# A change to a kernel

A Trainium2 kernel in raw Bass. Each change is traced through the code before it is run; then its result is given, and at the end why.

## The inputs

From the reference program:

~~~python
kernel_name = 'mk_adj_preln_d1_adj_r2_d31cf9'
_drawn_inputs = setup_inputs
def setup_inputs(seed: int=0):
    np.random.seed(seed)
    _w = jnp.asarray
    def _rec_inputs():
        import jax
        import jax.numpy as jnp
        _gk = jax.random.key(seed)
        x = 7.22e-05 + 1 * jax.random.normal(jax.random.fold_in(_gk, 1), (32, 256, 512), jnp.float32)
        _w = (1.0 + jnp.arange(256, dtype=jnp.float32)) ** (-0.5)
        _w = _w / _w.mean()
        _pij = jnp.clip(0.03125 * _w[:, None] * _w[None, :], 0.0, 1.0)
        _a = jax.random.uniform(jax.random.fold_in(_gk, 2), (32, 256, 256)) < _pij
        _a = jnp.logical_or(_a, jnp.swapaxes(_a, -1, -2))
        _a = jnp.logical_or(_a, jnp.eye(256, dtype=bool))
        _af = _a.astype(jnp.float32)
        _af = _af * jax.random.uniform(jax.random.fold_in(_gk, 3), (32, 256, 256), jnp.float32, 0.05, 4.42607)
        adj = _af
        return (x, adj)
    x, adj = _rec_inputs()
    def _L0_gnn_setup():
        import jax, jax.numpy as jnp
        import numpy as np
        NUM_HEADS = 16
        key = jax.random.key(seed)
        ks = jax.random.split(key, 7)
        B, N, D = (16, 256, 512)
        return {'x': jax.random.normal(ks[0], (B, N, D), dtype=jnp.float32), 'spatial_encoding': jax.random.normal(ks[1], (B, N, N), dtype=jnp.float32), 'edge_encoding': jax.random.normal(ks[2], (B, N, N), dtype=jnp.float32), 'Wq': jax.random.normal(ks[3], (D, D), dtype=jnp.float32) * D ** (-0.5), 'Wk': jax.random.normal(ks[4], (D, D), dtype=jnp.float32) * D ** (-0.5), 'Wv': jax.random.normal(ks[5], (D, D), dtype=jnp.float32) * D ** (-0.5), 'Wo': jax.random.normal(ks[6], (D, D), dtype=jnp.float32) * D ** (-0.5)}
    _L0_gnn_all = _L0_gnn_setup()
    _L0_gnn_in = {k: v for k, v in _L0_gnn_all.items() if k in ('Wq', 'Wk', 'Wv', 'Wo')}
    del _L0_gnn_all
    return {'x': x, 'adj': adj, 'L0_gnn_Wq': _L0_gnn_in['Wq'], 'L0_gnn_Wk': _L0_gnn_in['Wk'], 'L0_gnn_Wv': _L0_gnn_in['Wv'], 'L0_gnn_Wo': _L0_gnn_in['Wo']}
def setup_inputs(seed=0):
    import zlib
    import numpy as np
    out = dict(_drawn_inputs(seed))
    spreads = {}
    factors = {'L0_gnn_Wq': 2.92, 'L0_gnn_Wk': 2.868}
    for name, (base, spread) in spreads.items():
        noise = np.random.default_rng([zlib.crc32(name.encode()), seed]).standard_normal(out[name].shape)
        drawn = base * np.exp(spread * noise) if base else spread * noise
        out[name] = jnp.asarray(drawn.astype(out[name].dtype))
    for name, factor in factors.items():
        out[name] = (out[name] * factor).astype(out[name].dtype)
    return out
~~~

## The kernel

This version passes the check below. Parts that the changes do not touch are left out, as marked.

~~~python
from contextlib import ExitStack
import concourse.bass as bass
from concourse import mybir
ALU = mybir.AluOpType
ACT = mybir.ActivationFunctionType
AX_X = mybir.AxisListType.X
F32 = mybir.dt.float32
F32R = mybir.dt.float32r
F16 = mybir.dt.float16
I32 = mybir.dt.int32
P = 128
HEADS = 16
EPS = 1e-5
GREATEST = 3.4e38
EXPONENT = 0x7F800000
LEAST_SCALE = 2.0 ** -100
W_TOP, SUM_TOP, H_TOP = 2.0 ** 14, 2.0 ** 15, 2.0 ** 9
PRODUCTS = {"qk": 24, "v": 12, "y": 12, "h": 4, "o": 4}
JOBS = {
# ... lines 20 to 49 stand in the diff
                if j[4] == PRODUCTS[j[0]]]
    return [(kind, n, d - 1) for kind, n, d, _, end in JOBS[HEADS - 1]
            if end == PRODUCTS[kind] and not (first and d < 1)]
def attention_block(nc, x, adj, wq, wk, wv, wo_t, out):
    B, N, D = x.shape
    NT = N // P
    KT = D // P
    HD = D // HEADS
    G = P // HD
    HALF = D // 2
    HH = HEADS // 2
# ... lines 61 to 63 left out
    QUADS = HEADS // 4
    UNTOP = 1.0 / (W_TOP * H_TOP)
    V_UNTOP = 1.0 / (2.0 * SUM_TOP)
    HALF_SCALE = 0.5 * float(D) ** -0.5
    STACKED = 16 * 3
# ... lines 69 to 72 left out
    with ExitStack() as ctx:
        def sb(name, shape, dt=F32):
            return ctx.enter_context(nc.sbuf_tensor(name, shape, dt))
        def psum(name):
            return ctx.enter_context(nc.psum_tensor(name, [P, 512], F32))
        def sem(name):
            return ctx.enter_context(nc.semaphore(name))
# ... lines 80 to 86 stand in the diff
        x_in = sb("x_in", [P, NT, D])
        x_res = sb("x_res", [P, NT, D])
        h = sb("h", [P, NT, D])
        y = sb("y", [P, NT, D])
# ... lines 91 to 103 left out
        mask = sb("mask", [P, 4 * NT])
        factor = sb("factor", [P, 4 * NT])
        o_raw = [sb(f"o_raw{i}", [P, 2, 2 * NT, VW - 1]) for i in range(2)]
        probs = [sb(f"probs{i}", [P, NT, N]) for i in range(2)]
# ... lines 108 to 118 stand in the diff
        var_eps = sb("var_eps", [P, NT])
        minus_mean = sb("minus_mean", [P, NT])
        minus_half = sb("minus_half", [P, NT])
        rstd = sb("rstd", [P, NT])
        ident = sb("ident", [P, P])
        s_ps = [psum(f"s_ps{i}") for i in range(3)]
        pT_ps = [psum(f"pT_ps{i}") for i in range(2)]
        o_ps = psum("o_ps")
        job_ps = [psum(f"job_ps{i}") for i in range(2)] + [s_ps[0], pT_ps[1]]
        turn_ps = [pT_ps, s_ps[0:2], [s_ps[2], o_ps]]
        TURN_BANKS = [0, 1, 2, 1, 0, 2]
        w_loaded = [[sem(f"w_loaded{i}_{half}") for half in range(2)] for i in range(3)]
        wo_loaded = [sem(f"wo_loaded{half}") for half in range(2)]
        w_extent, w_sum, w_scales = sem("w_extent"), sem("w_sum"), sem("w_scales")
        w_clamped, w_floored = sem("w_clamped"), sem("w_floored")
        first_scaled, w_scaled, w_turned = sem("first_scaled"), sem("w_scaled"), sem("w_turned")
        first_high, first_split = sem("first_high"), sem("first_split")
        w_high, w_split = sem("w_high"), sem("w_split")
        q_scales = sem("q_scales")
        wo_high, wo_split = sem("wo_high"), sem("wo_split")
        ident_zero, constants = sem("ident_zero"), sem("constants")
        x_loaded, adj_loaded, res_loaded = sem("x_loaded"), sem("adj_loaded"), sem("res_loaded")
        adj_copied = sem("adj_copied")
        stats_done, moments = sem("stats_done"), sem("moments")
        mean_turned, eps_added = sem("mean_turned"), sem("eps_added")
        rstd_ready, h_ready = sem("rstd_ready"), sem("h_ready")
        h_high, h_split = sem("h_high"), sem("h_split")
        h_turned = [sem(f"h_turned{t}") for t in range(NT)]
# ... lines 147 to 153 stand in the diff
        pT_ready, pT_high, pT_split = sem("pT_ready"), sem("pT_high"), sem("pT_split")
        pv_done, folded1 = sem("pv_done"), sem("folded1")
        folded2 = sem("folded2")
        some_ready, rcp_ready = sem("some_ready"), sem("rcp_ready")
        masked, factor_ready, o_ready = sem("masked"), sem("factor_ready"), sem("o_ready")
        o_added = sem("o_added")
        o_copied, y_ready = sem("o_copied"), sem("y_ready")
        last_turned, last_high, last_taken = sem("last_turned"), sem("last_high"), sem("last_taken")
        last_added, last_o, last_ended, last_y = sem("last_added"), sem("last_o"), sem("last_ended"), sem("last_y")
        stored = [sem(f"stored{i}") for i in range(NT)]
        went_on = {e: sem(f"went_on_{e}") for e in ("dve", "pool", "sp")}
        block = ctx.enter_context(nc.Block())
        def settled(engine, name):
            engine.sem_inc(went_on[name], 1)
        def weight_waits(engine, i, half):
            engine.wait_ge(w_split, TURNS.index((i, half)) - 1)
        def bank(kind, n, b):
            if kind == "h":
                return 1 - n
            if isinstance(b, int) and (kind, n, b) == ("y", 1, B - 1):
                return 1 - BANK[kind, n]
            if isinstance(b, int) and (kind, n, b) in OTHER_BANK:
                return 1 - BANK[kind, n]
            if isinstance(b, int) and (kind, n, b) == ("v", 0, 0):
                return 3
            return BANK[kind, n]
        def count(kind, n, b):
            return b * PER_BATCH[kind] + (n + 1)
        def head_no(b, hh):
            return b * HEADS + hh
        def stack_count(half, b):
            return b * (2 * STACKED) + STACKED * (half + 1)
        @block.sync
        def _(sp):
            def stack(half, b, first):
                sp.wait_ge(taken["qk"], count("qk", 2 * half + 1, b))
                settled(sp, "sp")
                if not first:
                    sp.wait_ge(scores_ready, head_no(b, 0) + (HH * (half + 1) - HEADS))
                    settled(sp, "sp")
                for j in range(G):
                    for r, pair in enumerate((slice(1, 3), slice(0, 3, 2), slice(1, 4, 2))):
                        sp.dma_start(qk_stack[HD * r:HD * (r + 1), half, j, :, :, :].bitcast(F32),
                                     qk_parts[HD * j:HD * (j + 1), half, pair, :, :].bitcast(F32)
# ... lines 198 to 203 stand in the diff
                    for r, pair in enumerate((slice(1, 3), slice(0, 3, 2), slice(1, 4, 2))):
                        sp.dma_start(qk_stack[HD * r:HD * (r + 1), 0, j, :, n, :].bitcast(F32),
                                     qk_parts[HD * j:HD * (j + 1), 0, pair, n, :].bitcast(F32)
                                     ).then_inc((stacked, late_stacked)[n][j], 16)
            def turn_tokens(b, t, odd, first):
                sp.wait_ge(h_split, (b - 1) * NT + (t + 1))
                settled(sp, "sp")
                if not first:
                    sp.wait_ge(ended["qk"], count("qk", 0, b - 1))
# ... lines 213 to 218 stand in the diff
                sp.dma_start(x_in[:, :, :], x_d[b]).then_inc(x_loaded, 16)
            def load_adj(b):
                sp.wait_ge(adj_copied, b)
                settled(sp, "sp")
                sp.dma_start(adj_in[:, :, :], adj_d[b]).then_inc(adj_loaded, 16)
            sp.dma_start(x_in[:, :, :], x_d[0]).then_inc(x_loaded, 16)
# ... lines 225 to 228 left out
            sp.dma_start(adj_in[:, :, :], adj_d[0]).then_inc(adj_loaded, 16)
            load_tokens(1)
            for half in range(2):
                sp.dma_start(wo_in[half][:, :, :],
                             wo_t.rearrange("(k p) n -> p k n", p=P)[:, 2 * half:2 * half + 2, :]
                             ).then_inc(wo_loaded[half], 16)
            sp.dma_start(x_res[:, :, :], x_d[0]).then_inc(res_loaded, 16)
# ... lines 236 to 239 left out
            def body(b, odd, first, last):
# ... lines 241 to 243 left out
                if not (first or last):
                    turn_tokens(b + 1, 1, 1 - odd, False)
                if not (first or last):
                    load_adj(b + 1)
# ... lines 248 to 262 stand in the diff
                sp.dma_start(out_d[b, :, t, :], y[:, t, :]).then_inc(stored[t], 16)
            body(0, 0, True, False)
            with sp.Fori(1, B - 3, 2) as b:
# ... lines 266 to 270 left out
            for t in range(NT):
                sp.wait_ge(last_y, t + 1)
                sp.dma_start(out_d[B - 1, :, t, :], y[:, t, :]).then_inc(stored[t], 16)
            for t in range(NT):
                sp.wait_ge(stored[t], 16 * B)
        @block.tensor
        def _(pe):
            last_in = {}
            def begin(kind, n, d, b):
                i = bank(kind, n, b + d)
                if i in last_in:
                    was, m, e = last_in[i]
                    pe.wait_ge(taken[was], count(was, m, b + e))
                last_in[i] = (kind, n, d)
            def product(dst, lhs, rhs, start, stop):
                terms = [(k, a, c) for k in range(KT) for a, c in ((0, 0), (0, 1), (1, 0))]
                for i in range(max(start, 0), min(stop, len(terms))):
# ... lines 288 to 294 stand in the diff
                if start == 0:
                    begin(kind, n, d, b)
                if kind == "h":
# ... lines 298 to 302 left out
                elif kind == "qk":
                    half = PRODUCTS["qk"] // 2
                    early = isinstance(b, int) and b + d == 0
                    if n == 0 and start == 0:
                        if early:
                            pe.wait_ge(taken["h"], 1)
# ... lines 309 to 324 left out
                elif kind == "o":
                    if start == 0:
                        pe.wait_ge(o_ready, (b + d) * QUADS + 2 * (n + 1))
                    for k, t in [divmod(i, NT) for i in range(start, stop)]:
                        end = nc.tensor.transpose(ps[:, k * N + t * P:k * N + (t + 1) * P],
                                                  o[:, t, (2 * n + k) * P:(2 * n + k + 1) * P], ident[:, :])
                else:
                    half = PRODUCTS["y"] // 2
# ... lines 333 to 342 stand in the diff
            def scores(b, hh, early=False):
                if isinstance(b, int) and b == 0 and G <= hh < HH:
                    pe.wait_ge(late_stacked[hh % G], STACKED)
                elif hh % HH < G:
                    pe.wait_ge(stacked[hh % G], stack_count(hh // HH, b))
                if not early:
                    pe.wait_ge(shifted, head_no(b, hh) + (1 - bank_before(hh)))
                stack = qk_stack[:, hh // HH, hh % G, :, hh % HH // G, :]
                for t in range(NT):
                    end = nc.tensor.matmul(s_ps[SCORE_BANK[hh]][:, t * N:(t + 1) * N], stack[:, 0, t * P:(t + 1) * P],
                                           stack[:, 1, :], start=True, stop=True)
                end.then_inc(scores_ready, 1)
            def transpose_probs(b, hh, early):
# ... lines 356 to 358 left out
                elif hh == 1:
                    pe.wait_ge(taken["v"], count("v", 0, 0))
# ... lines 361 to 365 left out
            def values(b, hh, early):
                if hh % HH == 0:
                    pe.wait_ge(taken["v"], count("v", 2 * (hh // HH) + 1, b))
# ... lines 369 to 371 left out
                for t in range(NT):
                    q = (hh % 2) * NT + t
                    ps = o_ps[:, q * P:(q + 1) * P]
# ... lines 375 to 414 left out
            weight_waits(pe, WK, 1)
# ... lines 416 to 418 left out
            weight_waits(pe, WV, 0)
            job("v", 0, 0, 0, 12, 0)
            weight_waits(pe, WV, 1)
            scores(0, 2, True)
            job("v", 1, 0, 0, 12, 0)
            def body(b, odd, first, last):
                for hh in range(HEADS):
                    transpose_probs(b, hh, first and hh < 2)
                    if hh + AHEAD < HEADS:
# ... lines 428 to 433 stand in the diff
                        elif not first:
# ... lines 435 to 440 stand in the diff
                body(b, b % 2, b == 0, b == B - 1)
            def last_turn(k):
                if k == 2:
                    pe.wait_ge(o_ready, (B - 1) * QUADS + 3)
# ... lines 445 to 450 left out
            def last_product(n, start, stop):
                if start == 0:
                    begin("y", n, -1, B)
                    pe.wait_ge(taken["o"], count("o", 0, B - 1))
                elif start == 6:
# ... lines 456 to 462 stand in the diff
            last_turn(2)
            last_product(0, 0, 6)
            for hh in range(HEADS - 2, HEADS):
                values(B - 1, hh, False)
# ... lines 467 to 473 left out
        def _(act):
            def scale_first_weight():
                act.wait_ge(w_scales, 1)
                for k in range(2):
                    end = nc.scalar.activation(w_in[WQ][:, k, :], w_in[WQ][:, k, :], ACT.Copy,
                                               scale=w_scale[:, WQ, UNSCALE, k:k + 1])
# ... lines 480 to 489 left out
            def high_weight(i, half):
                at = TURNS.index((i, half))
                act.wait_ge(w_turned, at + 1)
                for j in range(2):
                    end = nc.scalar.activation(w_hi[i][:, 2 * j:2 * j + 2, half * HALF:(half + 1) * HALF],
                                               turn_ps[TURN_BANKS[at]][j][:, :].rearrange("p (k n) -> p k n", k=2), ACT.Copy)
                    if at < 2:
                        end.then_inc(first_high, 1)
# ... lines 498 to 504 stand in the diff
                if kind == "y" and not (isinstance(b, int) and b == 0):
                    act.wait_ge(stored[n], b * 16)
                act.wait_ge(ended[kind], count(kind, n, b))
                if kind == "h":
                    nc.scalar.activation(hT[0][:, :, 2 * n:2 * n + 2, :].rearrange("p t k c -> p t (k c)"),
                                         ps[:, :].rearrange("p (t c) -> p t c", t=NT),
                                         ACT.Relu).then_inc(high["h"], 1)
                elif kind == "qk":
                    nc.scalar.activation(qk_parts[:, n // 2, 1, n % 2, :], ps[:, 0:N], ACT.Copy,
                                         scale=q_scale[:, n:n + 1])
                    nc.scalar.activation(qk_parts[:, n // 2, 2, n % 2, :], ps[:, N:2 * N], ACT.Copy,
                                         scale=UNTOP).then_inc(high["qk"], 1)
                elif kind == "v":
                    t, half = n % NT, n // NT
                    if not early:
                        act.wait_ge(pv_done, head_no(b, 0) + (HH * (half + 1) - HEADS))
                    nc.scalar.activation(v_parts[:, t, half * HH:(half + 1) * HH, 0:HD],
# ... lines 522 to 531 stand in the diff
                    act.wait_ge(o_ready, b * QUADS + (pair // 2 - 1))
                nc.scalar.activation(o_raw[pair // 2 % 2][:, pair % 2, :, :],
                                     o_ps[:, :].rearrange("p (q c) -> p q c", c=P)[:, :, 0:LOW + HD],
                                     ACT.Copy).then_inc(o_copied, 1)
            def exponentials(b, hh, early):
# ... lines 537 to 539 left out
                for t in range(NT):
                    end = nc.scalar.activation(probs[hh % 2][:, t, :], minus[hh // 2 % 2][:, hh % 2, t, :], ACT.Exp,
                                               bias=bounds[:, hh // 2 % 4, 2 * (hh % 2) + t, BOUND:BOUND + 1],
                                               scale=-1.0)
# ... lines 544 to 581 left out
            def body(b, first, nearly, last):
                for hh in range(HEADS):
# ... lines 584 to 594 left out
                    elif not last:
                        exponentials(b + 1, 0, False)
                    for kind, n, d in ended_before(hh, first, last):
# ... lines 598 to 605 stand in the diff
                    if hh == HEADS - 3 and first:
# ... lines 607 to 614 stand in the diff
            body(B - 2, False, True, False)
# ... lines 616 to 623 stand in the diff
                dve.wait_ge(x_loaded, (b + 1) * 16)
                for t in tiles:
                    end = nc.vector.bn_stats(stats[:, t, :], x_in[:, t, :])
                end.then_inc(stats_done, 1)
            def moments_of(b, steps):
                dve.wait_ge(stats_done, steps)
                settled(dve, "dve")
                for t in range(NT):
                    end = nc.vector.bn_aggr(mean_var[:, t, :], stats[:, t, :])
                end.then_inc(moments, 1)
            def weight_extent(i, half):
                part = slice(2 * half, 2 * half + 2)
                dve.wait_ge(w_loaded[i][half], 16)
                nc.vector.tensor_reduce(w_scale[:, i, EXTENT, part], w_in[i][:, part, :], AX_X, ALU.max,
                                        apply_absolute_value=True).then_inc(w_extent, 1)
# ... lines 639 to 676 left out
            def take(kind, n, b):
                if kind == "y":
                    return
                ps = job_ps[bank(kind, n, b)]
                dve.wait_ge(high[kind], count(kind, n, b))
                if kind == "h":
                    low = hT[0][:, :, KT + 2 * n:KT + 2 * n + 2, :].rearrange("p t k c -> p t (k c)")
                    nc.vector.scalar_tensor_tensor(low, ps[:, :].rearrange("p (t c) -> p t c", t=NT), 0.0,
                                                   hT[0][:, :, 2 * n:2 * n + 2, :].rearrange("p t k c -> p t (k c)"),
                                                   ALU.max, ALU.subtract).then_inc(taken["h"], 1)
                elif kind == "qk":
# ... lines 688 to 690 left out
                    nc.vector.scalar_tensor_tensor(parts[:, 3, :], ps[:, N:2 * N], UNTOP,
                                                   parts[:, 2, :].bitcast(F32),
                                                   ALU.mult, ALU.subtract).then_inc(taken["qk"], 1)
                elif kind == "v":
                    t, half = n % NT, n // NT
                    part = v_parts[:, t, half * HH:(half + 1) * HH, :]
                    nc.vector.scalar_tensor_tensor(part[:, :, LOW:LOW + HD],
# ... lines 698 to 705 stand in the diff
                                               ALU.max, ALU.subtract).then_inc(h_split, 1)
            def shift(b, hh, early, fresh=False):
                pair = hh // 2
                if hh % 2 == 0 and not early:
                    dve.wait_ge(folded1, b * PAIRS + (pair - 1))
                    if hh % 4 == 0 and not fresh:
                        dve.wait_ge(some_ready, b * QUADS + (pair // 2 - 1))
# ... lines 713 to 727 left out
            def any_nonzero(b, quad, early=False, only=None):
                dve.wait_ge(folded2, b * PAIRS + 2 * (quad + 1))
                if not early:
                    dve.wait_ge(factor_ready, b * QUADS + (quad - 1))
                nc.vector.tensor_reduce(some[quad % 2][:, :], bounds[:, 2 * (quad % 2):2 * (quad % 2) + 2, :, :].rearrange(
                    "p r q c -> p (r q) c"), AX_X, ALU.max, apply_absolute_value=True).then_inc(some_ready, 1)
# ... lines 734 to 741 left out
            tokens_stats(0, range(NT))
            moments_of(0, 1)
            weight_extent(WQ, 0)
# ... lines 745 to 757 stand in the diff
            tokens_stats(1, range(NT))
            moments_of(1, 2)
            weight_scales(WV, 0)
            weight_scales(WV, 1)
            take("qk", 1, 0)
            dve.wait_ge(w_scales, 4)
# ... lines 764 to 772 left out
            def body(b, first, nearly, last):
                for hh in range(HEADS):
# ... lines 775 to 778 left out
                    if hh % 4 == 1 and not (first and hh == 1):
                        any_nonzero(*((b, hh // 4 - 1) if hh > 1 else (b - 1, QUADS - 1)), first and hh < 12)
                    for kind, n, d in ended_before(hh, first, last):
# ... lines 782 to 794 stand in the diff
                        low_tokens(1, hh - 1)
            body(0, True, False, False)
            with dve.Fori(1, B - 2) as b:
                body(b, False, False, False)
            body(B - 2, False, True, False)
# ... lines 800 to 807 stand in the diff
                sums = o_ps[:, :].rearrange("p (q c) -> p q c", c=P)
                any_nonzero(B - 1, quad, True, only=0)
                nc.vector.tensor_tensor(raw[:, 0, :, 0:HD], raw[:, 0, :, 0:HD], raw[:, 0, :, LOW:LOW + HD], ALU.add
                                        ).then_inc(last_added, 1)
                dve.wait_ge(pv_done, B * HEADS)
                nc.vector.reciprocal(row_scale[quad % 2][:, 2 * NT:], sums[:, :, ONES]).then_inc(rcp_ready, 1)
# ... lines 814 to 817 left out
                dve.wait_ge(rcp_ready, B * QUADS + 1)
                dve.wait_ge(o_ready, (B - 1) * QUADS + quad)
                nc.vector.scalar_tensor_tensor(factor[:, :], some[quad % 2][:, :], 0.0, row_scale[quad % 2][:, :],
                                               ALU.not_equal, ALU.mult).then_inc(last_added, 1)
                dve.wait_ge(last_added, 4)
                col = 4 * quad * HD
                nc.vector.tensor_tensor(
                    o[:, :, col:col + 4 * HD].rearrange("p t (h d) -> p h t d", h=4),
                    raw[:, :, :, 0:HD].rearrange("p r (h t) d -> p (r h) t d", h=2),
                    factor[:, :].rearrange("p (h t) -> p h t", h=4).unsqueeze(3).to_broadcast([P, 4, NT, HD]),
                    ALU.mult).then_inc(last_o, 1)
            def last_residual(t):
                if t == 0:
# ... lines 831 to 838 stand in the diff
            for t in range(NT):
                last_residual(t)
        @block.gpsimd
        def _(pool):
            nc.gpsimd.memset(ident[:, :], 0.0).then_inc(ident_zero, 1)
# ... lines 844 to 848 left out
            def normalise(b, first):
# ... lines 850 to 853 left out
                nc.gpsimd.tensor_scalar(var_eps[:, :], mean_var[:, :, 1], EPS, H_TOP ** -2, ALU.add,
                                        ALU.mult).then_inc(eps_added, 1)
# ... lines 856 to 868 left out
            def divide(b, quad):
                pool.wait_ge(some_ready, b * QUADS + (quad + 1))
# ... lines 871 to 873 left out
                pool.wait_ge(masked, b * QUADS + (quad + 1))
                pool.wait_ge(rcp_ready, b * QUADS + (quad + 1))
# ... lines 876 to 878 left out
                nc.gpsimd.tensor_tensor(raw[:, :, :, 0:HD], raw[:, :, :, 0:HD], raw[:, :, :, LOW:LOW + HD],
                                        ALU.add).then_inc(o_added, 1)
                pool.wait_ge(factor_ready, b * QUADS + (quad + 1))
                pool.wait_ge(o_added, b * QUADS + (quad + 1))
                col = 4 * quad * HD
                nc.gpsimd.tensor_tensor(
                    o[:, :, col:col + 4 * HD].rearrange("p t (h d) -> p h t d", h=4),
# ... lines 886 to 891 stand in the diff
                pool.wait_ge(taken["y"], count("y", t, b))
                nc.gpsimd.tensor_tensor(y[:, t, :], y[:, t, :], x_res[:, t, :], ALU.add).then_inc(y_ready, 1)
            def fold(b, pair, early):
# ... lines 895 to 897 left out
                nc.gpsimd.tensor_tensor(f1[:, :, :], src[:, :, 0:N // 2], src[:, :, N // 2:N],
                                        ALU.add).then_inc(folded1, 1)
                pool.wait_ge(folded1, b * PAIRS + (pair + 1))
                if not early:
                    pool.wait_ge(some_ready, b * QUADS + (pair // 2 - 1))
                nc.gpsimd.tensor_tensor(f2, f1[:, :, 0:N // 4], f1[:, :, N // 4:N // 2],
# ... lines 904 to 911 stand in the diff
                    end = nc.gpsimd.tensor_scalar(w_in[i][:, k, :], w_in[i][:, k, :],
                                                  w_scale[:, i, UNSCALE, k:k + 1], 1.0, ALU.mult, ALU.mult)
                end.then_inc(w_scaled, 1)
            def scale_out_weight(half):
                pool.wait_ge(wo_loaded[half], 16)
                for k in range(2):
                    row = wo_in[half][:, k, :]
                    end = nc.gpsimd.tensor_scalar(row, row, w_scale[:, WV, SCALE, 2 * half + k:2 * half + k + 1],
                                                  2.0 * SUM_TOP / H_TOP, ALU.mult, ALU.mult)
                end.then_inc(o_scaled, 1)
# ... lines 922 to 928 left out
            def body(b, first, nearly, last):
                for hh in range(HEADS):
                    if hh % 2 == 1:
# ... lines 932 to 935 left out
                        if hh in (5, 9, 13):
                            divide(b, hh // 4 - 1)
                        elif hh == 1 and not first:
# ... lines 939 to 946 stand in the diff
            body(0, True, False, False)
            with pool.Fori(1, B - 2) as b:
                body(b, False, False, False)
            body(B - 2, False, True, False)
# ... lines 951 to 972 left out
~~~

## The check

Each version is built for the chip and then run in the instruction-level simulator with its race detector on. The run must end, and the outputs must be finite and agree with the reference within bounds. A version can fail by a data race, a semaphore race, a deadlock, NaN or inf, wrong values, a read of memory that it has not written, or a refusal by the build. The simulator fills memory that was never written with NaN and refuses most reads of bytes that still belong to an earlier tile. The race detector takes semaphore waits and drains, with what follows from them, as order. Queue order serves between TensorE's matmuls and transposes, except in the row-tile case below; on another engine it does not order a compute instruction's write after an earlier compute instruction's read, whatever the distance. It also counts as data races, when nothing orders them, two engines on one PSUM bank and 32-partition quadrant, reads included; two matmuls from different row tiles of one tiling mode into one bank and quadrant; and two Pool instructions in which different Q7 cores both read or both write the same 16 partitions, the cores being counted from each operand's start partition. A wait on an engine's compute instruction covers its earlier compute instructions. Most reads of SBUF or PSUM bytes last written under another tensor's name are refused, padding included.

## Change 1, to the kernel above

~~~diff
--- before.py
+++ after.py
@@ -20,30 +20,33 @@
     0: [("qk", 3, 0, 0, 12)],
     1: [("qk", 3, 0, 12, 24), ("v", 2, 0, 0, 2)],
     2: [("v", 2, 0, 2, 12), ("v", 3, 0, 0, 3)],
-    3: [("v", 3, 0, 3, 12), ("o", 1, -1, 0, 4)],
-    4: [("y", 0, -1, 0, 6)],
-    5: [("y", 0, -1, 6, 12)],
-    6: [("qk", 0, 1, 0, 12)],
-    7: [("qk", 0, 1, 12, 24)],
-    8: [("qk", 1, 1, 0, 12)],
-    9: [("qk", 1, 1, 12, 24)],
+    3: [("v", 3, 0, 3, 12)],
+    4: [("qk", 0, 1, 0, 12)],
+    5: [("qk", 0, 1, 12, 24)],
+    6: [("qk", 1, 1, 0, 12)],
+    7: [("qk", 1, 1, 12, 24)],
+    8: [("y", 0, -1, 0, 6)],
+    9: [("y", 0, -1, 6, 12)],
     10: [("qk", 2, 1, 0, 12)],
     11: [("qk", 2, 1, 12, 24)],
     12: [("y", 1, -1, 0, 6)],
-    13: [("y", 1, -1, 6, 12), ("o", 0, 0, 0, 4)],
+    13: [("y", 1, -1, 6, 12)],
     14: [("v", 0, 1, 0, 12)],
     15: [("v", 1, 1, 0, 12)],
 }
+FIRST_JOBS = {**JOBS, 4: [], 5: [], 6: JOBS[4], 7: JOBS[5], 8: JOBS[6], 9: JOBS[7], 12: [], 13: []}
+LAST_JOBS = {**{hh: [j for j in JOBS[hh] if j[2] < 1] for hh in JOBS}, 13: JOBS[13] + [("o", 0, 0, 0, 4)]}
 ORDER = [j[:2] for hh in range(HEADS) for j in JOBS[hh] if j[3] == 0]
 BANK = {job: i % 2 for i, job in enumerate(ORDER)}
-OTHER_BANK = [("v", 1, 0), ("qk", 3, 0), ("v", 2, 0), ("v", 3, 0)]
-PER_BATCH = {"h": 2, "qk": 4, "v": 4, "o": 2, "y": 2}
+BANK["o", 0] = 0
+OTHER_BANK = [("qk", 2, 0), ("qk", 2, 1), ("v", 1, 0), ("qk", 3, 0), ("v", 2, 0), ("v", 3, 0)]
+PER_BATCH = {"h": 2, "qk": 4, "v": 4, "o": 0, "y": 2}
 AHEAD = 3
 SCORE_BANK = [hh % 3 for hh in range(HEADS - 1)] + [1]
 def bank_before(hh):
     return next(n for n in range(1, HEADS) if SCORE_BANK[hh - n] == SCORE_BANK[hh])
 def jobs_at(hh, first, last):
-    return [j for j in JOBS[hh] if not (first and j[2] < 0) and not (last and j[2] > 0)]
+    return (FIRST_JOBS if first else LAST_JOBS if last else JOBS)[hh]
 def ended_before(hh, first, last):
     if hh:
         return [j[:3] for j in jobs_at(hh - 1, first, last)
@@ -80,7 +83,7 @@
         WQ, WK, WV = range(3)
         w_hi = [sb(f"w_hi{i}", [P, KT, D], F16) for i in range(3)]
         w_lo = [sb(f"w_lo{i}", [P, KT, D], F16) for i in range(3)]
-        wo_hi, wo_lo = sb("wo_hi", [P, KT, D], F32R), sb("wo_lo", [P, KT, D], F32R)
+        wo_hi, wo_lo = sb("wo_hi", [P, KT, D], F16), sb("wo_lo", [P, KT, D], F16)
         w_in = [sb(f"w_in{i}", [P, KT, D]) for i in range(3)]
         TURNS = [(WQ, 0), (WK, 0), (WQ, 1), (WK, 1), (WV, 0), (WV, 1)]
         SUMMED = [(WQ, 1), (WV, 0), (WV, 1)]
@@ -108,11 +111,14 @@
         pT_hi = [sb(f"pT_hi{i}", [P, NT, N], F16) for i in range(4)]
         pT_lo = [sb(f"pT_lo{i}", [P, NT, N], F16) for i in range(4)]
         o = sb("o", [P, NT, D])
-        oT_hi = sb("oT_hi", [P, KT, N], F32R)
-        oT_lo = sb("oT_lo", [P, KT, N], F32R)
+        o_parts = sb("o_parts", [P, 2, NT, 2, HALF], F16)
+        oT = [sb(f"oT{n}", [P, NT, 2, 2, P], F16) for n in range(2)]
         w_scale = sb("w_scale", [P, 3, 3, KT])
         EXTENT, SCALE, UNSCALE = range(3)
         q_scale = sb("q_scale", [P, KT])
+        wo_extent = sb("wo_extent", [P, KT])
+        wo_top = sb("wo_top", [P, 1])
+        wo_scale, wo_unscale = sb("wo_scale", [P, 1]), sb("wo_unscale", [P, 1])
         wo_in = [sb(f"wo_in{half}", [P, 2, D]) for half in range(2)]
         stats = sb("stats", [P, NT, 6])
         mean_var = sb("mean_var", [P, NT, 2])
@@ -147,7 +153,9 @@
         ended = {k: sem(f"ended_{k}") for k in PER_BATCH}
         high = {k: sem(f"high_{k}") for k in PER_BATCH if k != "y"}
         taken = {k: sem(f"taken_{k}") for k in PER_BATCH}
-        o_scaled = sem("o_scaled")
+        o_scaled, o_high, o_split = sem("o_scaled"), sem("o_high"), sem("o_split")
+        o_turned = [sem(f"o_turned{n}") for n in range(2)]
+        wo_steps, wo_turned, wo_leveled = sem("wo_steps"), sem("wo_turned"), sem("wo_leveled")
         stacked = [sem(f"stacked{j}") for j in range(G)]
         late_stacked = [sem(f"late_stacked{j}") for j in range(G)]
         scores_ready, shifted, exp_done = sem("scores_ready"), sem("shifted"), sem("exp_done")
@@ -198,6 +206,8 @@
                                      ).then_inc(stacked[j], 16)
                     if first and j == 0:
                         turn_tokens(1, 1, 1, True)
+                    if half == 1 and j == 1 and not first:
+                        turn_outputs(b - 1, 1)
             def first_stack(n):
                 sp.wait_ge(taken["qk"], count("qk", n, 0))
                 for j in range(G):
@@ -213,6 +223,12 @@
                     settled(sp, "sp")
                 sp.dma_start_transpose(hT[odd][:, t, :, :], h_parts[:, t, :, :].rearrange("p a d -> p (a d)")
                                        ).then_inc(h_turned[t], 16)
+            def turn_outputs(b, n):
+                sp.wait_ge(o_split, b * 2 + (n + 1))
+                settled(sp, "sp")
+                sp.dma_start_transpose(oT[n][:, :, :, :, :].rearrange("p t a k c -> p (t a k) c"),
+                                       o_parts[:, n, :, :, :].rearrange("p t a d -> p (t a d)")
+                                       ).then_inc(o_turned[n], 16)
             def load_tokens(b):
                 sp.wait_ge(h_ready, b)
                 settled(sp, "sp")
@@ -248,15 +264,16 @@
                 stack(1, b, first)
                 if first:
                     load_adj(1)
-                if not first:
-                    store(b - 1, 0)
                 if not last:
                     stack(0, b + 1, False)
                 if not ends:
                     turn_tokens(b + 2, 0, odd, False)
                 if not first:
+                    store(b - 1, 0)
                     store(b - 1, 1)
                     sp.dma_start(x_res[:, :, :], x_d[b]).then_inc(res_loaded, 16)
+                if not last:
+                    turn_outputs(b, 0)
             def store(b, t):
                 sp.wait_ge(y_ready, b * NT + (t + 1))
                 settled(sp, "sp")
@@ -288,7 +305,6 @@
                     k, a, c = terms[i]
                     end = nc.tensor.matmul(dst, lhs[a](k), rhs[c](k), start=i == 0, stop=i == len(terms) - 1)
                 return end
-            oT = (oT_hi, oT_lo)
             def job(kind, n, d, start, stop, b, odd=0):
                 tokens = hT[(odd + d) % 2]
                 ps = job_ps[bank(kind, n, b + d)]
@@ -333,10 +349,10 @@
                     if (n, start, b + d) == (0, 0, 0):
                         pe.wait_ge(wo_split, KT)
                     if n == 0 and start == 0:
-                        pe.wait_ge(taken["o"], count("o", 0, b + d))
+                        pe.wait_ge(o_turned[0], (b + d + 1) * 16)
                     if n == 0 and start <= half < stop:
-                        pe.wait_ge(taken["o"], count("o", 1, b + d))
-                    end = product(ps[:, :], [lambda k, v=v: v[:, k, n * P:(n + 1) * P] for v in oT],
+                        pe.wait_ge(o_turned[1], (b + d + 1) * 16)
+                    end = product(ps[:, :], [lambda k, a=a: oT[k // 2][:, n, a, k % 2, :] for a in range(2)],
                                   [lambda k, w=w: w[:, k, :] for w in (wo_hi, wo_lo)], start, stop)
                 if stop == PRODUCTS[kind]:
                     end.then_inc(ended[kind], 1)
@@ -428,6 +444,8 @@
                         scores(b, hh + AHEAD)
                     elif not last:
                         scores(b + 1, hh + AHEAD - HEADS)
+                    if first and hh == 8:
+                        pe.wait_ge(wo_steps, 5)
                     for was in range(hh - 2, hh) if hh % 2 == 0 else ():
                         if was >= 0:
                             values(b, was, first and was < 2)
@@ -435,6 +453,11 @@
                             values(b - 1, HEADS + was, False)
                     for kind, n, d, start, stop in jobs_at(hh, first, last):
                         job(kind, n, d, start, stop, b, odd)
+                    if first and hh == 5:
+                        pe.wait_ge(wo_steps, 4)
+                        pe.wait_ge(taken["v"], count("v", 2, 0))
+                        nc.tensor.transpose(job_ps[0][:, 0:P], wo_top[:, 0:1].to_broadcast([P, P]), ident[:, :]
+                                            ).then_inc(wo_turned, 1)
                 for i, (kind, n, d) in last_in.items():
                     last_in[i] = (kind, n, d - 1)
             for b in range(B):
@@ -456,7 +479,7 @@
                     pe.wait_ge(last_taken, 1)
                 else:
                     pe.wait_ge(last_taken, 2)
-                end = product(job_ps[bank("y", n, B - 1)][:, :], [lambda k, v=v: v[:, k, n * P:(n + 1) * P] for v in oT],
+                end = product(job_ps[bank("y", n, B - 1)][:, :], [lambda k, a=a: oT[k // 2][:, n, a, k % 2, :] for a in range(2)],
                               [lambda k, w=w: w[:, k, :] for w in (wo_hi, wo_lo)], start, stop)
                 if stop == 12:
                     end.then_inc(last_ended, 1)
@@ -498,7 +521,7 @@
                 if at >= 2:
                     end.then_inc(w_high, 1)
             def high_out_weight(k):
-                act.wait_ge(o_scaled, k // 2 + 1)
+                act.wait_ge(wo_leveled, k + 1)
                 nc.scalar.activation(wo_hi[:, k, :], wo_in[k // 2][:, k % 2, :], ACT.Copy).then_inc(wo_high, 1)
             def take(kind, n, b, early=False):
                 ps = job_ps[bank(kind, n, b)]
@@ -522,10 +545,17 @@
                                          ps[:, 0:HALF].rearrange("p (h d) -> p h d", d=HD), ACT.Copy,
                                          scale=V_UNTOP).then_inc(high["v"], 1)
                 elif kind == "o":
-                    nc.scalar.activation(oT_hi[:, 2 * n:2 * n + 2, :], ps[:, :].rearrange("p (k n) -> p k n", k=2),
-                                         ACT.Copy).then_inc(high["o"], 1)
+                    for t in range(NT):
+                        end = nc.scalar.activation(oT[0][:, t, 0, :, :],
+                                                   ps[:, :].rearrange("p (k n) -> p k n", k=2)[:, :, t * P:(t + 1) * P],
+                                                   ACT.Copy)
+                    end.then_inc(high["o"], 1)
                 else:
-                    nc.scalar.activation(y[:, n, :], ps[:, :], ACT.Copy).then_inc(taken["y"], 1)
+                    nc.scalar.activation(y[:, n, :], ps[:, :], ACT.Copy, scale=wo_scale[:, 0:1]).then_inc(taken["y"], 1)
+            def high_outputs(b, n):
+                act.wait_ge(o_ready, b * QUADS + 2 * (n + 1))
+                nc.scalar.activation(o_parts[:, n, :, 0, :], o[:, :, n * HALF:(n + 1) * HALF], ACT.Copy
+                                     ).then_inc(o_high, 1)
             def copy_outputs(b, pair, early):
                 act.wait_ge(pv_done, head_no(b, 2 * pair + 2))
                 if not early:
@@ -598,8 +628,8 @@
                         if (kind, n) in (("v", 3), ("y", 1)):
                             continue
                         take(kind, n, b + d, first and (kind, d) in (("v", 0), ("qk", 0)))
-                    if first and 6 <= hh < 6 + KT:
-                        high_out_weight(hh - 6)
+                    if first and 10 <= hh < 10 + KT:
+                        high_out_weight(hh - 10)
                     if hh == HEADS - 3 and not (first or last):
                         copy_adj(b + 1)
                     high_probs(b, hh, first and hh < 4)
@@ -607,8 +637,12 @@
                         copy_adj(b + 1)
                     if first and hh == 0:
                         split_tokens(1, True)
-                    if not (nearly or last) and hh == 10:
+                    if not first and hh == 3:
+                        high_outputs(b - 1, 1)
+                    if not (nearly or last) and hh == 11:
                         split_tokens(b + 2, False)
+                    if not last and hh == 14:
+                        high_outputs(b, 0)
             body(0, True, False, False)
             with act.Fori(1, B - 2) as b:
                 body(b, False, False, False)
@@ -616,8 +650,9 @@
             body(B - 1, False, False, True)
             for k in range(2, KT):
                 act.wait_ge(last_turned, k - 1)
-                nc.scalar.activation(oT_hi[:, k, :], s_ps[0][:, (k % 2) * N:(k % 2 + 1) * N], ACT.Copy
-                                     ).then_inc(last_high, 1)
+                nc.scalar.activation(oT[1][:, :, 0, k % 2, :],
+                                     s_ps[0][:, (k % 2) * N:(k % 2 + 1) * N].rearrange("p (t c) -> p t c", t=NT),
+                                     ACT.Copy).then_inc(last_high, 1)
         @block.vector
         def _(dve):
             def tokens_stats(b, tiles):
@@ -698,8 +733,33 @@
                                                    ps[:, 0:HALF].rearrange("p (h d) -> p h d", d=HD), V_UNTOP,
                                                    part[:, :, 0:HD], ALU.mult, ALU.subtract).then_inc(taken["v"], 1)
                 elif kind == "o":
-                    nc.vector.tensor_tensor(oT_lo[:, 2 * n:2 * n + 2, :], ps[:, :].rearrange("p (k n) -> p k n", k=2),
-                                            oT_hi[:, 2 * n:2 * n + 2, :].bitcast(F32), ALU.subtract).then_inc(taken["o"], 1)
+                    for t in range(NT):
+                        end = nc.vector.tensor_tensor(oT[0][:, t, 1, :, :],
+                                                      ps[:, :].rearrange("p (k n) -> p k n", k=2)[:, :, t * P:(t + 1) * P],
+                                                      oT[0][:, t, 0, :, :], ALU.subtract)
+                    end.then_inc(taken["o"], 1)
+            def out_weight_extent(half):
+                dve.wait_ge(wo_loaded[half], 16)
+                nc.vector.tensor_reduce(wo_extent[:, 2 * half:2 * half + 2], wo_in[half][:, :, :], AX_X, ALU.max,
+                                        apply_absolute_value=True).then_inc(wo_steps, 1)
+            def out_weight_top():
+                dve.wait_ge(wo_steps, 2)
+                dve.wait_ge(w_scales, len(TURNS))
+                nc.vector.tensor_tensor(wo_extent[:, :], wo_extent[:, :], w_scale[:, WV, SCALE, :], ALU.mult
+                                        ).then_inc(wo_steps, 1)
+                dve.wait_ge(wo_steps, 3)
+                nc.vector.tensor_reduce(wo_top[:, :], wo_extent[:, :], AX_X, ALU.max).then_inc(wo_steps, 1)
+            def out_weight_scale():
+                dve.wait_ge(wo_turned, 1)
+                nc.vector.tensor_reduce(wo_unscale[:, :], job_ps[0][:, 0:P], AX_X, ALU.max).then_inc(wo_steps, 1)
+                dve.wait_ge(wo_steps, 5)
+                nc.vector.tensor_scalar(wo_unscale[:, :], wo_unscale[:, :], LEAST_SCALE, 2.0 * SUM_TOP / H_TOP / W_TOP, ALU.max, ALU.mult
+                                        ).then_inc(wo_steps, 1)
+                dve.wait_ge(wo_steps, 6)
+                nc.vector.tensor_scalar(wo_scale[:, :].bitcast(I32), wo_unscale[:, :].bitcast(I32),
+                                        EXPONENT, None, ALU.bitwise_and).then_inc(wo_steps, 1)
+                dve.wait_ge(wo_steps, 7)
+                nc.vector.reciprocal(wo_unscale[:, :], wo_scale[:, :]).then_inc(wo_steps, 1)
             def low_tokens(b, t):
                 dve.wait_ge(h_high, b)
                 nc.vector.scalar_tensor_tensor(h_parts[:, t, 1, :], h[:, t, :], 0.0, h_parts[:, t, 0, :],
@@ -745,13 +805,14 @@
             weight_scales(WQ, 0)
             weight_extent(WK, 0)
             weight_scales(WK, 0)
+            weight_extent(WK, 1)
             low_weight(WQ, 0)
             for n in range(2):
                 take("h", n, 0)
             low_weight(WK, 0)
             dve.wait_ge(w_scales, 2)
             query_scales(0)
-            weight_extent(WK, 1)
+            out_weight_extent(0)
             weight_scales(WQ, 1)
             weight_scales(WK, 1)
             take("qk", 0, 0)
@@ -782,13 +843,16 @@
                         take(kind, n, b + d)
                     low_probs(b, hh, first and hh < 2)
                     if not (nearly or last):
-                        if hh == 3:
-                            tokens_stats(b + 2, range(0, 1))
-                        if hh == 6:
-                            tokens_stats(b + 2, range(1, NT))
-                            moments_of(b + 2, 2 * (b + 2))
-                        if hh == 11:
+                        if hh == 7:
+                            tokens_stats(b + 2, range(NT))
+                            moments_of(b + 2, b + 3)
+                        if hh == 14:
                             low_tokens(b + 2, 0)
+                    if first and hh == 4:
+                        out_weight_extent(1)
+                        out_weight_top()
+                    if first and hh == 6:
+                        out_weight_scale()
                     if not (first or last) and hh == 0:
                         low_tokens(b + 1, 1)
                     if first and hh in (1, 2):
@@ -800,8 +864,9 @@
             body(B - 1, False, False, True)
             def last_low(k):
                 dve.wait_ge(last_high, k - 1)
-                nc.vector.tensor_tensor(oT_lo[:, k, :], s_ps[0][:, (k % 2) * N:(k % 2 + 1) * N],
-                                        oT_hi[:, k, :].bitcast(F32), ALU.subtract).then_inc(last_taken, 1)
+                nc.vector.tensor_tensor(oT[1][:, :, 1, k % 2, :],
+                                        s_ps[0][:, (k % 2) * N:(k % 2 + 1) * N].rearrange("p (t c) -> p t c", t=NT),
+                                        oT[1][:, :, 0, k % 2, :], ALU.subtract).then_inc(last_taken, 1)
             def last_outputs():
                 quad = QUADS - 1
                 raw = o_raw[quad % 2]
@@ -831,8 +896,8 @@
                     dve.wait_ge(res_loaded, B * 16)
                 dve.wait_ge(stored[t], (B - 1) * 16)
                 dve.wait_ge(last_ended, t + 1)
-                nc.vector.tensor_tensor(y[:, t, :], job_ps[bank("y", t, B - 1)][:, :], x_res[:, t, :], ALU.add
-                                        ).then_inc(last_y, 1)
+                nc.vector.scalar_tensor_tensor(y[:, t, :], job_ps[bank("y", t, B - 1)][:, :], wo_scale[:, 0:1],
+                                               x_res[:, t, :], ALU.mult, ALU.add).then_inc(last_y, 1)
             last_low(2)
             last_outputs()
             last_low(3)
@@ -886,6 +951,11 @@
                     raw[:, :, :, 0:HD].rearrange("p r (h t) d -> p (r h) t d", h=2),
                     factor[:, :].rearrange("p (h t) -> p h t", h=4).unsqueeze(3).to_broadcast([P, 4, NT, HD]),
                     ALU.mult).then_inc(o_ready, 1)
+            def low_outputs(b, n):
+                pool.wait_ge(o_high, b * 2 + (n + 1))
+                settled(pool, "pool")
+                nc.gpsimd.tensor_tensor(o_parts[:, n, :, 1, :], o[:, :, n * HALF:(n + 1) * HALF], o_parts[:, n, :, 0, :],
+                                        ALU.subtract).then_inc(o_split, 1)
             def residual(b, t):
                 if t == 0:
                     pool.wait_ge(res_loaded, (b + 1) * 16)
@@ -904,8 +974,13 @@
                                         ALU.add).then_inc(folded2, 1)
             def low_out_weight(k):
                 pool.wait_ge(wo_high, k + 1)
-                nc.gpsimd.tensor_tensor(wo_lo[:, k, :], wo_in[k // 2][:, k % 2, :], wo_hi[:, k, :].bitcast(F32),
+                nc.gpsimd.tensor_tensor(wo_lo[:, k, :], wo_in[k // 2][:, k % 2, :], wo_hi[:, k, :],
                                         ALU.subtract).then_inc(wo_split, 1)
+            def level_out_weight():
+                pool.wait_ge(wo_steps, 8)
+                for k in range(KT):
+                    row = wo_in[k // 2][:, k % 2, :]
+                    nc.gpsimd.tensor_scalar(row, row, wo_unscale[:, 0:1], 1.0, ALU.mult, ALU.mult).then_inc(wo_leveled, 1)
             def scale_weight(i, half):
                 pool.wait_ge(w_scales, TURNS.index((i, half)) + 1)
                 for k in range(2 * half, 2 * half + 2):
@@ -939,8 +1014,14 @@
                             divide(b - 1, QUADS - 1)
                     if not (nearly or last) and hh == 7:
                         normalise(b + 2, False)
-                    if first and hh in (7, 9, 11, 13):
-                        low_out_weight((hh - 7) // 2)
+                    if first and hh == 8:
+                        level_out_weight()
+                    if first and hh in (11, 12, 13, 14):
+                        low_out_weight(hh - 11)
+                    if not first and hh == 3:
+                        low_outputs(b - 1, 1)
+                    if not last and hh == 15:
+                        low_outputs(b, 0)
                     for kind, n, d in ended_before(hh, first, last):
                         if kind == "y":
                             residual(b + d, n)
~~~

### Trace

1. The hunks, in order.
- Job tables: `y` moves to hh 8, 9, 12, 13. `o` leaves all bodies but the last. `FIRST_JOBS` and `LAST_JOBS` are new, `BANK["o", 0] = 0`, and `OTHER_BANK` gains qk2 of batches 0 and 1.
- Buffers: `wo_hi/lo` become F16, `o_parts` and `oT[2]` replace `oT_hi/lo`, and small `wo_*` tiles and semaphores are new.
- SP: `turn_outputs`, with the stores moved after `turn_tokens`.
- PE: `y` waits on `o_turned`, and the `wo_top` transpose goes into `job_ps[0]`.
- ACT: `high_out_weight` waits on `wo_leveled`; `high_outputs`; scaled y copy; last oT pieces.
- DVE: extent, top and scale of Wo; stats moved to hh 7; low tokens moved to hh 14; `weight_extent(WK, 1)` earlier.
- Pool: `low_outputs`, `level_out_weight`, later `low_out_weight`.

2. Banks. ORDER is qk3, v2, v3, qk0, qk1, y0, qk2, y1, v0, v1, so BANK is 0,1,0,1,0,1,0,1,0,1. In body 0, the flips give qk3=1, v2=0, v3=1; then qk0(1)=1 at hh 6, qk1(1)=0 at hh 8, qk2(1)=1 at hh 10, v0(1)=0, v1(1)=1. The only symbolic b on ACT and DVE lies in bodies 1 to B-3, where qk2 belongs to batch 2 or more, so the new tuples match in integer bodies on every engine.

3. Does the `wo_top` transpose at PE hh 5 meet another user of bank 0? Before it: `pe.wait_ge(taken["v"], count("v", 2, 0))`, which is 3, the value after v2 leaves bank 0. After it: qk1(1) starts at hh 8, behind `pe.wait_ge(wo_steps, 5)`, and step 5 is the DVE reduce that reads `job_ps[0]`. Bank 0 is guarded on both sides.

4. Deadlock in that handshake? DVE steps: extent(0)=1, extent(1)=2, product=3, top=4 at DVE hh 4. PE needs 4 at the end of hh 5. DVE hh 4 needs probabilities whose transpose PE issued at hh 4. DVE hh 6 waits `wo_turned` 1, from PE hh 5; `FIRST_JOBS[5]` is empty, so DVE takes nothing at hh 6. The new wait at PE hh 8 then needs only DVE hh 6. Pool hh 8 needs step 8, ACT hh 10 needs `wo_leveled`, Pool hh 11 needs `wo_high`. No cycle.

5. Who orders the reads of raw `wo_in` by `out_weight_extent` against Pool's in-place `scale_out_weight`? The formula multiplies by `w_scale[WV, SCALE]` afterwards, so it wants unscaled bytes. For half 0, extent(0) is issued before `weight_scales(WV, ...)`; Pool needs those scales, and a wait on `w_scales` 5 or 6 covers the DVE's earlier read. For half 1 the read is at DVE hh 4 of body 0. `scale_out_weight(1)` itself waits only on `wo_loaded[1]`. Its call stands in lines left out (922-928 or 932-935), so whether it comes after the DVE's hh 4 cannot be read. This stays open: a call behind a wait on DVE work of hh 5 would not be a race.

6. Does `level_out_weight` read rows Pool just wrote? It waits only on `wo_steps` 8. Pool's own `fold` waits `folded1`, issued after the scaling if the scaling is earlier, and such a wait covers Pool's earlier instructions. With the call unseen, this shares the uncertainty of step 5.

7. Numbers. Scaled Wo is Wo·SCALE·2·SUM_TOP/H_TOP; if both extents read unscaled bytes, `wo_unscale` before masking is its maximum over W_TOP, clamped. Masking the exponent gives a power of two at or below it, so levelled Wo then stays below 2·2^14 = 32768, inside fp16. The y copy and `last_residual` multiply back by `wo_scale`. Every partition reduces the same 128 transposed tops, so the scale is uniform. ACT first reads `wo_scale` at y(0), long after its own wait on `wo_leveled`, which follows step 8.

8. Transpose layout. `o_parts[:, n]` is [128, NT·2·256 = 1024] in F16; the output is [128, 8, 128] indexed (t a k), c. PE reads `oT[k // 2][:, n, a, k % 2, :]`, where the partition is the column within block k, matching `w[:, k, :]`. The Trainium skill (DMA page) wants 2-byte dtype, SBUF destination, partitions in multiples of 16 and HWDGE; all hold. It also warns that two transposing streams corrupt each other; both transposes are issued on SP, one stream.

9. Overwrites of `oT`. `turn_outputs(b, 0)` follows `store(b - 1, 1)`, whose `y_ready` wait implies y1(b-1) ended, the last reader of oT[0]. `turn_outputs(b - 1, 1)` in body b follows the store of y1(b-2) in the previous body. Both old reads are covered.

10. Overwrites of `o_parts` and `o`. ACT `high_outputs(b, 0)` at hh 14 waits only on `o_ready`. Was the previous transpose done reading? PE y0(b-1) waited `o_turned[0]` at 16·b, and ACT took y0(b-1) around hh 10. For n=1, y(b-2) in the previous body gives the same chain. `o`: ACT's read is ordered by Pool's `o_high` wait; Pool's own read precedes its next `o` write behind `o_added`. Counts: `o_high` and `o_split` reach 2b+1 at hh 14/15 and 2b+2 at the next hh 3, matching the waits.

11. SP order in a middle body: `turn_tokens(b + 2, 0)` now waits for DVE hh 14 before the stores. y0(b) in the next body waits stored[0] at 16·b, and the earlier store completes independently. `turn_outputs(b - 1, 1)` inside `stack(1, b)` waits Pool hh 3, which waits ACT hh 3 and divide at Pool hh 1; the remaining stack pieces j=2,3 are first needed by scores 10 and 11, at PE hh 7 and 8. No cycle.

12. `qk_parts` is now rewritten earlier: qk0(b+1) at hh 4-5. Its stack readers were waited by `scores(b, 0..3)`, and in batch 0 by scores 4 to 7, issued by PE hh 4, while qk0(1) starts at hh 6. `moments_of(b + 2, b + 3)`: two stats in the prologue, one per body, so body 0 expects 3. It matches.

13. Tail. `o` runs once, count 1, in bank 0 at hh 13, behind v3 in `last_in`; it fills oT[0] after y1(B-2), and PE order makes ACT's wait on `ended["o"]` cover those reads. `last_product` of y0 uses bank 1, y1 bank 0. oT[1] is filled by ACT and DVE pieces counted 1, 2 in `last_high` and `last_taken`. Space: wo shrinks by 8 KiB, and oT's 8 KiB becomes 4+4.

14. Weighing. Every traced chain closes except the DVE read of raw `wo_in[1]` at hh 4 against Pool's scaling, whose call is out of sight. The early placement of extent(0), ahead of the scales that gate Pool, and the later one of extent(1) fit a scaling of half 1 that comes late, but do not prove it. The riskiest access visible is the transpose into `job_ps[0]`, closed by `pe.wait_ge(wo_steps, 5)`. The forecast is a pass, with a data race on `wo_in[1]` as the main alternative.

Verdict before the run: it passes the check (chance of passing: 62 in 100).

### Result

The version failed with a semaphore race.

~~~text
SemaphoreRace: SP (I-228) increments semaphore 164:stacked3 from 192 to 208 and is not ordered after PE (I-1411)'s wait for it >= 192, which can be met by SP (I-204) (incremented it to 160), SP (I-205) (incremented it to 176), SP (I-206) (incremented it to 192) and also by SP (I-205) (incremented it to 176), SP (I-206) (incremented it to 192) and this update: on hardware the wait may pass after either.
~~~

## Trying a fix

The message has SP raising `stacked3` from 192 to 208 unordered against PE's wait for 192. Each half adds 48 per piece, so 192 completes half 1 of batch 1, awaited by `scores(1, 11)` at PE hh 8; 208 belongs to `stack(0, 2)`. That call waits for `taken["qk"]` of qk1(2) and for `scores_ready` 24, heads 0 to 7 of batch 1. The move of qk1 in `JOBS` from hh 8-9 to hh 6-7 set the race off: its end no longer implies PE hh 8. Pieces 0 to 2 are awaited at hh 5 to 7, before qk1 ends. A repair can make half 0 wait for `scores(b, 11)` of the previous batch, `scores_ready` 16b+12. Raising the existing wait keeps the new job table. For half 1, qk3 at hh 1 follows the awaited scores at hh 0, so its count stays.

~~~diff
--- before.py
+++ after.py
@@ -198,5 +198,5 @@
                 settled(sp, "sp")
                 if not first:
-                    sp.wait_ge(scores_ready, head_no(b, 0) + (HH * (half + 1) - HEADS))
+                    sp.wait_ge(scores_ready, head_no(b, 0) + G * (half - 1))
                     settled(sp, "sp")
                 for j in range(G):
~~~

For half 0 the offset becomes -4, so SP adds to `stacked[3]` only after `scores(b, 11)` has passed its wait and finished; half 1 keeps offset 0. No cycle arises: that score needs `stack(1, b)`, issued earlier on SP, and the new stack is first needed at PE hh 13. The remaining risk is a fault hidden behind this one, in the output transposes, the tail or the left-out scaling of `wo_in[1]`. The printed counts favour a pass. Chance of passing: 76 in 100.

The patched version passed the check.

The run confirms that this order removes the semaphore race and that the check finds no further fault; the patched version was not run on a chip. The patch cures the fault by raising one wait, but it holds back pieces 0 to 2 as well, which were already ordered. The old wait kept at the top, with a wait for the higher count before piece 3 alone, would leave those free, and separate semaphores for the two halves are another place to mend.

## Why change 1 failed

The deciding rule is that an increment which a wait does not count must be ordered after that wait, or after the increments that it counted. The Trainium skill's DMA page gives the ground: with two DMAs in flight on one semaphore, a wait can pass before the earlier one has landed. On a chip PE could then read stale `qk_stack`; not run. Before the change, PE issued the qk1 product behind that wait.

The trace in hindsight. Step 11 held the deciding number, "first needed by scores 10 and 11, at PE hh 7 and 8", but used it only to rule out a cycle. Step 12 noticed that the qk jobs came earlier and tested only the reuse of `qk_parts`. No step counted `stacked`, although both halves increment it, or asked whether `stack(0, b + 1)` still followed every PE wait for half 1. It was assumed that the guards of the data also ordered the counts.

Steps 5 and 6 and the closing weight put the main risk on `wo_in[1]`. The patched version leaves those lines alone and passed, so the check found no race there. Step 14 also called the transpose into `job_ps[0]` the riskiest visible access, and its claim that every other chain closes left out the shared count on `stacked`, whose lines are printed. The bank and count arithmetic of steps 2 and 13 recounts correctly.

To carry over. When a change moves a job earlier and its completion gates a DMA, list the waits on the semaphore which that DMA increments that do not count its increment. Check for each that the increment is still ordered after the wait, or else after the increments that the wait counted. A cumulative count shared by two buffer halves needs this check even when the data of each half is guarded.
